# A change to a kernel

A Trainium2 kernel in raw Bass. Each change is traced through the code before it is run; then its result is given, and at the end why.

## The inputs

From the reference program:

~~~python
kernel_name = 'mk_early_fusion_d1_tok_img768_r4_9acc3d'
~~~

The reference program's inputs, by name, type and shape:

~~~text
x: float32 [8, 3, 512, 192]
txt: float32 [8, 128, 192]
L0_tok_freq_bands: float32 [6]
L0_tok_W: float32 [192, 6912]
L0_attn_Wk: float32 [192, 768]
L0_attn_Wv: float32 [192, 768]
L0_attn_Wq: float32 [4, 192, 768]
L0_attn_Wt: float32 [4, 64, 64]
L0_attn_bt: float32 [4, 64]
L0_attn_gt: float32 [4, 64]
L0_attn_betat: float32 [4, 64]
L0_attn_Wf: float32 [3072, 768]
L0_attn_bf: float32 [768]
L0_attn_gf: float32 [768]
L0_attn_betaf: float32 [768]
L0_attn_Wo: float32 [768, 192]
L0_attn_bo: float32 [192]
L0_ffn_slot_params: float32 [192, 8, 4]
L0_ffn_scale: float32 []
L0_ffn_W_down: float32 [8, 192, 24]
L0_ffn_b_down: float32 [8, 24]
L0_ffn_W_up: float32 [8, 24, 192]
L0_ffn_b_up: float32 [8, 192]
~~~

## The kernel

This version passes the check below. Parts that the changes do not touch are left out, as marked.

~~~python
from contextlib import ExitStack
import math
import concourse.bass as bass
from concourse import mybir
F32 = mybir.dt.float32
I32 = mybir.dt.int32
BF16 = mybir.dt.bfloat16
ALU = mybir.AluOpType
ACT = mybir.ActivationFunctionType
AX_X = mybir.AxisListType.X
P = 128
BATCH, NIMG, NTXT, DIM = 8, 512, 128, 192
NTOK = NIMG + NTXT
TPB = NTOK // P
TILES = BATCH * TPB
TAIL = DIM - P
# ... lines 17 to 20 left out
HALF = 256
# ... lines 22 to 25 left out
INNER = HEADS * DH
# ... lines 27 to 34 left out
def tokenizer(nc, x, txt, bands, tok_w, h, ident, staging, later_weights):
    PAIRS = BANDS // 2
    NS = COORDS // TAIL
    STEPS = 2 * PAIRS
    RING = 2
    with ExitStack() as ctx:
        def sb(name, shape, dt):
            return ctx.enter_context(nc.sbuf_tensor(name, shape, dt))
        def sem(name):
            return ctx.enter_context(nc.semaphore(name))
# ... lines 45 to 52 left out
        xt = sb("xt", [P, 2, NS, HALF], F32)
        near = sb("near", [P, NS, HALF], I32)
        feat = sb("feat", [P, RING, 2 * NS, HALF], F32)
        low = sb("f_low", [P, RING, 2 * NS, HALF], BF16)
        acc = ctx.enter_context(nc.psum_tensor("acc", [P, 2, 2, 512], F32))
        def high(r):
            return feat[:, r].bitcast(BF16)[:, :, 1::2]
        x_in = [sem(f"x_in{i}") for i in range(2)]
# ... lines 61 to 69 left out
        FIRST = ((0, 0), (1, 0), (0, 1), (0, 2), (1, 1), (1, 2))
        LATER = tuple((u, i) for u in range(2) for i in range(PAIRS))
        def at(b, p):
# ... lines 73 to 84 left out
        with nc.Block() as block:
            @block.sync
            def _(sp):
# ... lines 88 to 128 left out
            def _(pe):
# ... lines 130 to 165 left out
            def _(act):
# ... lines 167 to 216 left out
            def _(dve):
                def reduce(b, p):
# ... lines 219 to 227 left out
                    nc.vector.scalar_tensor_tensor(
# ... lines 229 to 231 left out
                        op0=ALU.mult, op1=ALU.subtract).then_inc(reduced, 1)
# ... lines 233 to 236 left out
                def lows(b, p):
# ... lines 238 to 242 left out
                    nc.vector.tensor_tensor(low[:, r], feat[:, r], high(r), ALU.subtract).then_inc(low_ready, 1)
# ... lines 244 to 247 left out
                def batch(b):
                    for p in range(STEPS):
                        if new_pair(b, p):
                            i = at(b, p)[1]
                            for part in range(2):
                                slots = slice(part * NS, (part + 1) * NS)
                                dve.wait_ge(w_hi_ready, 2 * i + part + 1)
                                nc.vector.tensor_tensor(w_b[:, i, slots, DIM:2 * DIM], w_f[i][:, slots],
                                                        w_b[:, i, slots, 0:DIM], ALU.subtract).then_inc(w_lo_ready, 1)
# ... lines 257 to 273 left out
            def _(pool):
                nc.gpsimd.memset(ident[:, :], 0.0).then_inc(zeroed, 1)
# ... lines 276 to 282 stand in the diff
        def sem(name):
            return ctx.enter_context(nc.semaphore(name))
# ... lines 285 to 289 left out
        ps_f = ctx.enter_context(nc.psum_tensor("ps_f", [P, 4, 512], F32))
        wt_in, bias_in, wo_in, small_in = (sem(n) for n in ("wt_in", "bias_in", "wo_in", "small_in"))
        halved, folded, fold_hi, fold_lo = sem("halved"), sem("folded"), sem("fold_hi"), sem("fold_lo")
        kv_hi_done, kv_lo_done, wo_hi_done, wo_lo_done = (sem(n) for n in (
            "kv_hi_done", "kv_lo_done", "wo_hi_done", "wo_lo_done"))
        bias_hi, bias_split, bias_lo, signs_done = sem("bias_hi"), sem("bias_split"), sem("bias_lo"), sem("signs_done")
        bn_done, mean_done, var_done, rstd_done = sem("bn_done"), sem("mean_done"), sem("var_done"), sem("rstd_done")
# ... lines 297 to 308 stand in the diff
                    for sign in range(2):
                        act.dma_start(w[n][:, sign, :], a[n]).then_inc(small_in, 16)
# ... lines 311 to 314 left out
                for u in range(PAIRS):
                    act.wait_ge(folded, u + 1)
                    nc.scalar.activation(w['q_hi'][:, :, u * P:(u + 1) * P],
                                         ps_f[:, u % 4, 0:2 * P].rearrange("p (n c) -> p n c", n=2),
                                         ACT.Copy).then_inc(fold_hi, 1)
                    if u == 2:
                        nc.scalar.activation(w['kv_hi'], kv_f, ACT.Copy).then_inc(kv_hi_done, 1)
                    if u == 8:
                        act.wait_ge(bias_in, 16)
                        nc.scalar.activation(w['q_lo'][TAIL:P, 1, :], bias[TAIL:P, :], ACT.Copy).then_inc(bias_hi, 1)
                    if u == 14:
                        act.wait_ge(bias_split, 1)
                        nc.scalar.activation(
# ... lines 328 to 333 stand in the diff
                act.wait_ge(small_in, 16 * 8)
            @block.gpsimd
            def _(pool):
                def rstd(k):
                    n = slice(k * PART, (k + 1) * PART)
                    pool.wait_ge(mean_done, (k + 1) * PART)
                    nc.gpsimd.tensor_tensor(stats[:, n, 1], stats[:, n, 1], eps, ALU.add).then_inc(var_done, 1)
                    pool.wait_ge(var_done, k + 1)
                    nc.gpsimd.tensor_tensor(stats[:, n, 1], stats[:, n, 1], w['half'][:, 0:PART],
                                            ALU.pow).then_inc(rstd_done, 1)
                PART = 8
                eps = w['eps'][:, 0:PART]
                nc.gpsimd.memset(w['half'][:, :], -0.5).then_inc(halved, 1)
                nc.gpsimd.memset(w['eps'][:, :], LN_EPS).then_inc(eps_set, 1)
                pool.wait_ge(halved, 1)
                pool.wait_ge(eps_set, 1)
                pool.wait_ge(kv_hi_done, 1)
                nc.gpsimd.tensor_tensor(w['kv_lo'], kv_f, w['kv_hi'], ALU.subtract).then_inc(kv_lo_done, 1)
# ... lines 352 to 354 left out
                nc.gpsimd.tensor_tensor(w['wo_lo'][:, :, :], wo_f[:, :, :], w['wo_hi'][:, :, :],
                                        ALU.subtract).then_inc(wo_lo_done, 1)
                for k in range(2, TILES // PART):
                    rstd(k)
                pool.wait_ge(rstd_done, TILES // PART)
            @block.tensor
            def _(pe):
# ... lines 362 to 370 left out
            def _(dve):
                def row_stats(n):
# ... lines 373 to 376 left out
                    for k in range(n, n + 2):
                        dve.wait_ge(bn_done, k + 1)
                        nc.vector.bn_aggr(stats[:, k, :], bn[:, k % 4, :]).then_inc(mean_done, 1)
                for n in range(0, 8, 2):
                    row_stats(n)
                for u in range(PAIRS):
                    dve.wait_ge(fold_hi, u + 1)
                    cols = slice(u * P, (u + 1) * P)
                    src = ps_f[:, u % 4, 0:2 * P].rearrange("p (n c) -> p n c", n=2)
                    nc.vector.tensor_tensor(w['q_lo'][:, 0, cols], src[:, 0], w['q_hi'][:, 0, cols], ALU.subtract)
                    nc.vector.tensor_tensor(w['q_lo'][0:TAIL, 1, cols], src[0:TAIL, 1], w['q_hi'][0:TAIL, 1, cols],
# ... lines 388 to 393 stand in the diff
                                   for v in (bias[:, :], w['q_lo'][:, 1, :]))
                        nc.vector.tensor_tensor(bias_rest[LOW:LOW + 1], next(of_head), next(of_head),
                                                ALU.subtract).then_inc(bias_split, 1)
                dve.wait_ge(small_in, 16 * 8)
# ... lines 398 to 404 stand in the diff
    PER_BATCH = WF_CHUNKS // BATCH
    KBUF = (0, 1, 2, 0, 1, 2, 0, 1, 2, 3)
    with ExitStack() as ctx:
        def sb(name, shape, dt):
# ... lines 409 to 418 stand in the diff
        v_hi = sb("v_hi", [P, 4, HH, KVW], BF16)
# ... lines 420 to 437 stand in the diff
            return (b if isinstance(b, int) else b[1]) % 2
        def last_of(b):
            return b - 1 if isinstance(b, int) else (b[0], b[1] - 1)
# ... lines 441 to 446 left out
        with nc.Block() as block:
            @block.sync
            def _(sp):
                def load(c):
                    k = c % PER_BATCH % 2
                    if c >= 2:
# ... lines 453 to 496 stand in the diff
                    for s in (kpos_lo_ready, kneg_lo_ready, v_hi_ready, v_lo_ready):
                        pe.wait_ge(s, 2 * (TPB * b + t) + hf + 1)
# ... lines 499 to 516 left out
                all_batches(pe, batch)
                for hf in range(2):
                    accumulate(BATCH - 1, TPB - 1, hf, False)
# ... lines 520 to 534 stand in the diff
                    if not (early and 2 * t + hf < 3):
                        act.wait_ge(summed, 2 * n + hf - 2)
                    src = ps_p[:, hf, 0, 0:HC].rearrange("p (h d) -> p h d", h=HH)
                    nc.scalar.activation(kf[:, m, :, 0, :], src, ACT.Relu)
                    nc.scalar.activation(kf[:, m, :, 1, :], src, ACT.Relu, scale=-1.0).then_inc(kf_ready, 1)
                    nc.scalar.activation(v_hi[:, m, :, 0:DH], ps_p[:, hf, 1, 0:HC].rearrange("p (h d) -> p h d", h=HH),
                                         ACT.Copy).then_inc(v_hi_ready, 1)
                def store_kv(of, hf):
                    b = number(of)
                    act.wait_ge(summed, 2 * TPB * b + 2 * (TPB - 1) + hf + 1)
                    nc.scalar.activation(kv_hi[:, b, hf * HH:(hf + 1) * HH, :],
                                         ps_kv[:, side(of), hf, 0:HH * KVW].rearrange("p (h d) -> p h d", h=HH),
                                         ACT.Copy).then_inc(kv_hi_ready, 1)
                def batch(of, first, last):
                    b = number(of)
                    for t in range(TPB):
                        n = TPB * b + t
                        key_features(n, t, 0, first)
# ... lines 553 to 583 stand in the diff
                    if not (early and 2 * t + hf < 3):
                        dve.wait_ge(summed, 2 * n + hf - 2)
                    nc.vector.tensor_tensor(kf_lo[:, m, :, 1, :], kf[:, m, :, 1, :], kf_hi[:, m, :, 1, :],
                                            ALU.subtract).then_inc(kneg_lo_ready, 1)
                    dve.wait_ge(v_hi_ready, 2 * n + hf + 1)
                    nc.vector.tensor_tensor(v_lo[:, m, :, 0:DH], ps_p[:, hf, 1, 0:HC].rearrange("p (h d) -> p h d", h=HH),
                                            v_hi[:, m, :, 0:DH], ALU.subtract).then_inc(v_lo_ready, 1)
                def store_kv(of, hf):
                    b = number(of)
                    dve.wait_ge(kv_hi_ready, 2 * b + hf + 1)
                    nc.vector.tensor_tensor(kv_lo[:, b, hf * HH:(hf + 1) * HH, :],
                                            ps_kv[:, side(of), hf, 0:HH * KVW].rearrange("p (h d) -> p h d", h=HH),
                                            kv_hi[:, b, hf * HH:(hf + 1) * HH, :],
                                            ALU.subtract).then_inc(kv_lo_ready, 1)
                def batch(of, first, last):
                    b = number(of)
                    for t in range(TPB):
                        n = TPB * b + t
                        halves(n, t, 0, first)
# ... lines 603 to 627 stand in the diff
            @block.gpsimd
            def _(pool):
                def batch(b, first):
                    for t in range(TPB):
                        n = TPB * b + t
                        for hf in range(2):
# ... lines 634 to 637 left out
                            nc.gpsimd.tensor_tensor(kf_lo[:, m, :, 0, :], kf[:, m, :, 0, :], kf_hi[:, m, :, 0, :],
                                                    ALU.subtract).then_inc(kpos_lo_ready, 1)
                            if t < PER_BATCH:
                                c = PER_BATCH * b + t
                                cols = slice(hf * HC, (hf + 1) * HC)
                                pool.wait_ge(wf_hi_ready, c + 1)
                                last = nc.gpsimd.tensor_tensor(w['wf_lo'][:, c, cols], wf_f[:, t % 2, cols],
                                                               w['wf_hi'][:, c, cols], ALU.subtract)
                                if hf == 1:
                                    last.then_inc(wf_lo_ready, 1)
                batch(0, True)
                with pool.Fori(1, BATCH) as b:
# ... lines 650 to 658 stand in the diff
    for name, shape in (('sl', (4, NP_)), ('sl_sq', (4, NP_)), ('wd', (2, EXPERTS, HID)), ('wu', (2, DIM)),
                        ('mask', (2, P)), ('own', (P,))):
        size = math.prod(shape)
        flat = big[:, at:at + size]
# ... lines 663 to 666 left out
        ex[name] = flat
        at += size
    return ex
def row_factors(nc, dve, ex, n, sem, base):
    root, fac = ex['root'], ex['fac']
    nc.vector.scalar_tensor_tensor(out=fac[:, n], in0=root[:, 0, n], scalar=DIM ** 0.5, in1=root[:, 1, n],
                                   op0=ALU.mult, op1=ALU.mult).then_inc(sem, 1)
    dve.wait_ge(sem, base + 1)
    nc.vector.tensor_scalar(fac[:, n], fac[:, n], L2_EPS, None, ALU.add).then_inc(sem, 1)
    dve.wait_ge(sem, base + 2)
    nc.vector.reciprocal(fac[:, n], fac[:, n]).then_inc(sem, 1)
    dve.wait_ge(sem, base + 3)
    nc.vector.tensor_tensor(fac[:, n], fac[:, n], root[:, 0, n], ALU.mult).then_inc(sem, 1)
    dve.wait_ge(sem, base + 4)
    nc.vector.scalar_tensor_tensor(out=ex['shift'][:, n], in0=ex['st'][:, n, 0], scalar=-1.0, in1=fac[:, n],
                                   op0=ALU.mult, op1=ALU.mult).then_inc(sem, 1)
def attend(nc, a, ex, w, x_kept, shared, kv_hi, kv_lo, h, ident):
# ... lines 684 to 686 left out
    NO = GH // OCT
    OC = OCT * DH
    FC = INNER // P
    HC = INNER // 2
    RING = 3
    with ExitStack() as ctx:
        def sb(name, shape, dt):
            return ctx.enter_context(nc.sbuf_tensor(name, shape, dt))
        def sem(name):
            return ctx.enter_context(nc.semaphore(name))
# ... lines 697 to 702 left out
        x = flat[:, RING * OC + INNER + OC:].bitcast(BF16).rearrange("p (k n) -> p k n", k=4)
# ... lines 704 to 716 left out
        yst = sb("y_stats", [P, 2], F32)
        ps_a = ctx.enter_context(nc.psum_tensor("ps_a", [P, 3, 512], F32))
# ... lines 719 to 725 stand in the diff
                 "y_turned ys_done ys_lo_done out_proj h_part h_done "
                 "ex_zero ex_const ex_in ex_bn ex_aggr ex_kept ex_var ex_root ex_steps").split()
        s = {n: sem("at_" + n) for n in names}
        turned = [sem(f"at_o_turned{n}") for n in range(2)]
# ... lines 730 to 732 left out
        class Tile:
            def __init__(self, t):
                self.t = t
                self.real = not isinstance(t, int) or 0 <= t < TILES
# ... lines 737 to 746 left out
        def count(tile, k, n):
            return n * tile.t + k + 1
# ... lines 749 to 782 left out
        def free_bank(eng, tile, use):
            k = USES.index(use)
            while True:
# ... lines 786 to 788 left out
                if isinstance(tile.t, int) and tile.t < -1:
                    return
                of, readers = read_after(tile, USES[k])
                if of.real:
                    for name, unit_, n in readers:
                        eng.wait_ge(s[name], count(of, unit_, n))
                    return
        KEPT = TPB * (BATCH - 1)
# ... lines 797 to 804 stand in the diff
                                        (slice(TAIL, P), 2, a['slots'][0:TAIL, 1]),
                                        (slice(TAIL, P), 3, a['slots'][0:TAIL, 0])):
                    sp.dma_start(sl[rows, k, :], source).then_inc(s["ex_in"], 16)
                sp.dma_start(wd[:, 0], a['w_down'][:, 0]).then_inc(s["ex_in"], 16)
                sp.dma_start(wd[0:TAIL, 1], a['w_down'][0:TAIL, 1]).then_inc(s["ex_in"], 16)
                sp.dma_start(wd[TAIL:TAIL + 1, 1], a['b_down'].rearrange("h n -> n h").unsqueeze(0),
# ... lines 811 to 816 left out
                for lo, hi, k in ((0, P, 0), (P, DIM, 1)):
                    sp.dma_start(wu[TAIL:TAIL + EXPERTS, 1, lo:hi],
# ... lines 819 to 822 left out
                def turn_outputs(tile, j):
                    sp.wait_ge(s["o_lo_done"], count(tile, j, NO))
                    if (n := earlier(tile, j, NO, 2)) is not None:
# ... lines 826 to 834 stand in the diff
                            load_x(t + 1)
                        turn_outputs(Tile(t), j)
            @block.tensor
# ... lines 838 to 844 stand in the diff
                    nc.tensor.matmul(out, x[:, 0], w['q_hi'][:, 0, cols], start=True, stop=False)
                    nc.tensor.matmul(out, x[:, 0], w['q_lo'][:, 0, cols], start=False, stop=False)
                    nc.tensor.matmul(out, x[:, 2], w['q_hi'][:, 0, cols], start=False, stop=False)
                    nc.tensor.matmul(out, x[:, 1], w['q_hi'][:, 1, cols], start=False, stop=False)
                    nc.tensor.matmul(out, x[:, 3], w['q_lo'][:, 1, cols], start=False,
                                     stop=True).then_inc(s["queries"], 1)
                def turn_octet(tile, j):
                    pe.wait_ge(s["q_scaled"], count(tile, j, NO))
                    if (n := earlier(tile, 2 * j, 2 * NO, 1)) is not None:
                        pe.wait_ge(s["phi_done"], n)
                    for i in range(PAIRS):
                        last = nc.tensor.transpose(
                            ps_t[:, i * P:(i + 1) * P],
                            z[:, j % 2, 2 * i:2 * i + 2].rearrange("p h d -> p (h d)"), ident[:, :])
                    last.then_inc(s["q_turned"], 1)
                def attend_octet(tile, j):
# ... lines 861 to 863 left out
                    for n in range(OCT):
                        if n % PAIRS == 0:
                            pe.wait_ge(s["phi_lo_done"], count(tile, 2 * j + n // PAIRS, 2 * NO))
# ... lines 867 to 876 left out
                def fuse(tile, j):
                    pe.wait_ge(turned[j % 2], 16 * count(tile, j // 2, NO // 2))
# ... lines 879 to 889 left out
                def turn_y(tile, n, use_tile):
                    pe.wait_ge(s["y_norm"], count(tile, 0, 1))
# ... lines 892 to 927 left out
            def _(act):
                def gelu(tile, j):
                    act.wait_ge(s["queries"], count(tile, j, NO))
# ... lines 931 to 983 left out
            def _(dve):
# ... lines 985 to 1051 left out
                    nc.vector.tensor_copy(ex['st'][:, tile.t, :], ex['now'][:, :]).then_inc(s["ex_kept"], 1)
# ... lines 1053 to 1124 left out
            def _(pool):
# ... lines 1126 to 1130 left out
                    nc.gpsimd.tensor_tensor(ssq[:, j % 2], ssq[:, j % 2], w['half'][:, 0:OCT],
                                            ALU.pow).then_inc(s["q_rstd"], 1)
# ... lines 1133 to 1139 left out
                def rstd_y(tile):
                    pool.wait_ge(s["y_aggr"], count(tile, 0, 1))
                    nc.gpsimd.tensor_tensor(yst[:, 1:2], yst[:, 1:2], w['eps'][:, 0:1], ALU.add).then_inc(s["y_var"], 1)
                    pool.wait_ge(s["y_var"], count(tile, 0, 1))
                    nc.gpsimd.tensor_tensor(yst[:, 1:2], yst[:, 1:2], w['half'][:, 0:1], ALU.pow).then_inc(s["y_rstd"], 1)
                def low_ys(tile):
                    pool.wait_ge(s["ys_done"], count(tile, 1, 2))
                    if (n := earlier(tile, 0, 1, 1)) is not None:
                        pool.wait_ge(s["out_proj"], n)
                    nc.gpsimd.tensor_tensor(ys_lo[:, :], ys, ys_hi, ALU.subtract).then_inc(s["ys_lo_done"], 1)
                def row_roots():
                    n = slice(0, KEPT)
                    var, root, half = ex['st'][:, n, 1], ex['root'], ex['half']
                    pool.wait_ge(s["ex_kept"], KEPT + 1)
                    nc.gpsimd.tensor_tensor(root[:, 0, n], var, ex['eps'][:, n], ALU.add).then_inc(s["ex_var"], 1)
                    nc.gpsimd.tensor_tensor(root[:, 1, n], var, half[:, 1, n], ALU.pow).then_inc(s["ex_root"], 1)
                    pool.wait_ge(s["ex_var"], 1)
                    nc.gpsimd.tensor_tensor(root[:, 0, n], root[:, 0, n], half[:, 0, n], ALU.pow).then_inc(s["ex_root"], 1)
                    norms = ex['sl_n'][:, :, :].rearrange("p k q -> p (k q)")
                    pool.wait_ge(s["ex_steps"], 2)
                    nc.gpsimd.tensor_tensor(norms, norms, half[:, 1, 0:4 * SLOTP], ALU.pow).then_inc(s["ex_root"], 1)
# ... lines 1161 to 1178 left out
                def slot(tile, j):
# ... lines 1180 to 1184 left out
                    if j == 4 and tile.prev().real:
                        rstd_y(tile.prev())
                    if j == 0 and tile.prev().prev().real:
# ... lines 1188 to 1193 stand in the diff
                low_ys(Tile(TILES - 1))
def soft_experts(nc, ex, out, h, ident):
    GROUPS = 2
    GB = BATCH // GROUPS
# ... lines 1198 to 1205 left out
    with ExitStack() as ctx:
        def sb(name, shape, dt=F32):
            return ctx.enter_context(nc.sbuf_tensor(name, shape, dt))
        def sem(name):
            return ctx.enter_context(nc.semaphore("ff_" + name))
        st, root, fac, shift, sl = (ex[n] for n in ("st", "root", "fac", "shift", "sl"))
        bn = sb("bn4", [P, 6])
        warm = sb("warm4", [P, 1])
        xn = sb("xn4", [P, TILES, DIM])
        xt = sb("xt4", [P, TILES // 2, 3 * P])
# ... lines 1216 to 1252 left out
        with nc.Block() as block:
            @block.sync
            def _(sp):
# ... lines 1256 to 1263 left out
            def _(pool):
# ... lines 1265 to 1275 left out
                nc.gpsimd.tensor_tensor(root[:, 1, n], st[:, n, 1], ex['half'][:, 1, n], ALU.pow).then_inc(s["roots"], 1)
                pool.wait_ge(s["var"], 1)
                nc.gpsimd.tensor_tensor(root[:, 0, n], root[:, 0, n], ex['half'][:, 0, n],
                                        ALU.pow).then_inc(s["roots"], 1)
            @block.vector
            def _(dve):
# ... lines 1282 to 1289 left out
                def normalize(pair):
                    if 2 * pair + 1 >= LAST:
                        dve.wait_ge(s["fac_steps"], 5)
                    for n in (2 * pair, 2 * pair + 1):
                        last = nc.vector.tensor_scalar(xn[:, n, :], h[:, n, :], fac[:, n:n + 1], shift[:, n:n + 1],
                                                       ALU.mult, ALU.add)
                    last.then_inc(s["xn_odd"], 1)
# ... lines 1297 to 1386 left out
            def _(act):
                def normalize(pair):
                    if 2 * pair + 1 >= LAST:
                        act.wait_ge(s["fac_steps"], 5)
                    for n in (2 * pair, 2 * pair + 1):
                        last = nc.scalar.activation(xn[:, n, :], h[:, n, :], ACT.Identity, bias=shift[:, n:n + 1],
                                                    scale=fac[:, n:n + 1])
                    last.then_inc(s["xn_even"], 1)
# ... lines 1395 to 1472 left out
            def _(pe):
                def turn_x(pair):
                    side = "odd" if pair % 2 else "even"
                    pe.wait_ge(s["xn_" + side], pair // 2 + 1)
                    if pair >= 4:
                        pe.wait_ge(s["xt_" + side], pair // 2 - 1)
                    both = xn[:, 2 * pair:2 * pair + 2, :].rearrange("p t d -> p (t d)")
                    for k in range(3):
                        last = nc.tensor.transpose(turn_bank(pair)[:, k * P:(k + 1) * P], both[:, k * P:(k + 1) * P],
                                                   ident[:, :])
                    last.then_inc(s["turned"], 1)
                def logits_of(g):
# ... lines 1485 to 1488 left out
                    for t in range(TPB):
                        for part in range(2):
                            for c in range(GB):
                                pair, odd = divmod(TPB * (GB * g + c) + t, 2)
# ... lines 1493 to 1554 left out
                def mix(g, r):
# ... lines 1556 to 1567 left out
                    for t in range(nt):
                        at = slice((t0 + t) * P, (t0 + t + 1) * P)
# ... lines 1570 to 1604 left out
def early_fusion_kernel(nc, a, out):
    with ExitStack() as ctx:
        def sb(name, shape, dt):
            return ctx.enter_context(nc.sbuf_tensor(name, shape, dt))
        h = sb("h", [P, TILES, DIM], F32)
        ident = sb("ident", [P, P], F32)
        staging = sb("staging", [P, QCOLS // P * INNER // 2], F32)
        NQ = G * HEADS // 2 * 2 * P
        wq_t = staging[:, 0:NQ].rearrange("p (n c) -> p n c", c=2 * P)
        kv_f = staging[:, NQ:NQ + 4 * INNER].rearrange("p (k c) -> p k c", k=2)
# ... lines 1615 to 1625 stand in the diff
                 'betaf': sa("betaf", [P, INNER // P], F32), 'bf': sa("bf", [P, INNER], F32),
                 'eps': sa("eps", [P, 8], F32), 'bo': sa("bo", [P, DIM], F32), 'half': sa("half", [P, TILES], F32),
                 'q_hi': sa("q_hi", [P, 2, QCOLS], BF16), 'q_lo': sa("q_lo", [P, 2, QCOLS], BF16),
# ... lines 1629 to 1638 stand in the diff
def _layout(i):
    import numpy as _np
    f = {k: _np.asarray(v) for k, v in i.items()}
    q = COORDS - TAIL
# ... lines 1643 to 1652 left out
    wq_t = _np.concatenate([wq, wq[:, :, P:]], axis=2)
# ... lines 1654 to 1688 left out
~~~

## The check

Each version is built for the chip and then run in the instruction-level simulator with its race detector on. The run must end, and the outputs must be finite and agree with the reference within bounds. A version can fail by a data race, a semaphore race, a deadlock, NaN or inf, wrong values, a read of memory that it has not written, or a refusal by the build. The simulator fills memory that was never written with NaN and refuses most reads of bytes that still belong to an earlier tile. The race detector takes semaphore waits and drains, with what follows from them, as order. Queue order serves between TensorE's matmuls and transposes, except in the row-tile case below; on another engine it does not order a compute instruction's write after an earlier compute instruction's read, whatever the distance. It also counts as data races, when nothing orders them, two engines on one PSUM bank and 32-partition quadrant, reads included; two matmuls from different row tiles of one tiling mode into one bank and quadrant; and two Pool instructions in which different Q7 cores both read or both write the same 16 partitions, the cores being counted from each operand's start partition. A wait on an engine's compute instruction covers its earlier compute instructions. Most reads of SBUF or PSUM bytes last written under another tensor's name are refused, padding included.

## Change 1, to the kernel above

~~~diff
--- before.py
+++ after.py
@@ -276,7 +276,33 @@
                 pool.wait_ge(zeroed, 1)
                 nc.gpsimd.affine_select(out=ident[:, :], in_=ident[:, :], compare_op=ALU.not_equal, fill=1.0,
                                         base=0, pattern=[[-1, P]], channel_multiplier=1).then_inc(ident_ready, 1)
-def attention_weights(nc, a, w, wq_t, kv_f, stats, h, ident):
+class KeyInputs:
+    LEAD = 3
+    RING = (0, 1, 2, 0, 1, 2, 0, 1, 2, 3)
+    PERIOD = len(RING)
+    def __init__(self, nc, sb, sem, xn):
+        self.nc = nc
+        self.xn = xn
+        self.xs = sb("x_halves", [P, 2, 3 * P], BF16)
+        self.xt = sb("x_turned", [P, 4, 3, P], BF16)
+        self.norm, self.high, self.low, self.kept = (sem("x_" + n) for n in ("norm", "high", "low", "kept"))
+        self.turned = [sem(f"x_turned{n}") for n in range(4)]
+    def place(self, half, k):
+        half, k = half + k // self.PERIOD, k % self.PERIOD
+        return self.RING[k], self.RING.count(self.RING[k]) * half + self.RING[:k].count(self.RING[k])
+    def normalize(self, h, stats, n):
+        self.nc.vector.tensor_scalar(self.xn[:, :], h[:, n, :], stats[:, n, 0:1], stats[:, n, 1:2],
+                                     ALU.subtract, ALU.mult).then_inc(self.norm, 1)
+    def high_half(self, x):
+        self.nc.scalar.activation(self.xs[:, x, 0:DIM], self.xn[:, :], ACT.Copy).then_inc(self.high, 1)
+    def low_half(self, x):
+        self.nc.vector.tensor_tensor(self.xs[:, x, 2 * P:3 * P], self.xn[:, 0:P], self.xs[:, x, 0:P], ALU.subtract)
+        self.nc.vector.tensor_tensor(self.xs[:, x, DIM:2 * P], self.xn[:, P:DIM], self.xs[:, x, P:DIM],
+                                     ALU.subtract).then_inc(self.low, 1)
+    def turn(self, sp, n):
+        at, _ = self.place(n // self.PERIOD, n % self.PERIOD)
+        sp.dma_start(self.xt[:, at], self.xs[:, n % 2, :], transpose=True).then_inc(self.turned[at], 16)
+def attention_weights(nc, a, w, wq_t, kv_f, x, stats, h, ident):
     with ExitStack() as ctx:
         def sb(name, shape, dt):
             return ctx.enter_context(nc.sbuf_tensor(name, shape, dt))
@@ -297,12 +323,18 @@
         eps_set = sem("eps_set")
         LOW = 96
         PAIRS = G * HEADS // 2
+        FIRST = 17
         with nc.Block() as block:
             @block.sync
             def _(sp):
                 sp.dma_start(wt[:, :, :], a['wt_diag']).then_inc(wt_in, 16)
                 sp.dma_start(bias[TAIL:P, :], a['bias_rows']).then_inc(bias_in, 16)
                 sp.dma_start(wo_f[:, :, :], a['wo']).then_inc(wo_in, 16)
+                for n in range(x.LEAD):
+                    sp.wait_ge(x.low, n + 1)
+                    x.turn(sp, n)
+                for n in range(x.LEAD):
+                    sp.wait_ge(x.turned[n], 16)
             @block.scalar
             def _(act):
                 for n in ('gt', 'betat'):
@@ -328,6 +360,12 @@
                             w['q_lo'][LOW:LOW + 1, 1, :].rearrange("p (g h d) -> p g h d", g=G, h=HEADS),
                             bias_rest[LOW:LOW + 1].unsqueeze(2).broadcast_to([1, G, HEADS, DH]),
                             ACT.Copy).then_inc(bias_lo, 1)
+                    if FIRST <= u < FIRST + x.LEAD:
+                        n = u - FIRST
+                        act.wait_ge(x.norm, n + 1)
+                        if n >= 2:
+                            act.wait_ge(x.turned[n - 2], 16)
+                        x.high_half(n % 2)
                     if u == 4:
                         act.wait_ge(wo_in, 16)
                         nc.scalar.activation(w['wo_hi'][:, :, :], wo_f[:, :, :], ACT.Copy).then_inc(wo_hi_done, 1)
@@ -388,6 +426,16 @@
                                             ALU.subtract).then_inc(fold_lo, 1)
                     if 8 + 2 * u < TILES:
                         row_stats(8 + 2 * u)
+                    if FIRST < u <= FIRST + x.LEAD:
+                        n = u - FIRST - 1
+                        dve.wait_ge(x.high, n + 1)
+                        x.low_half(n % 2)
+                    if FIRST <= u < FIRST + x.LEAD:
+                        n = u - FIRST
+                        dve.wait_ge(rstd_done, 1)
+                        if n:
+                            dve.wait_ge(x.low, n)
+                        x.normalize(h, stats, n)
                     if u == 12:
                         dve.wait_ge(bias_hi, 1)
                         of_head = (v[LOW:LOW + 1].rearrange("p (g h d) -> p g h d", g=G, h=HEADS)[:, :, 0, :]
@@ -398,7 +446,7 @@
                 for n, sign in (('gt', 0), ('betat', 1)):
                     nc.vector.tensor_scalar(w[n][:, sign, :], w[n][:, sign, :], -1.0, None,
                                             ALU.mult).then_inc(signs_done, 1)
-def keys_and_values(nc, a, w, x_kept, wf_f, kv_hi, kv_lo, stats, h, ident):
+def keys_and_values(nc, a, w, x, x_kept, wf_f, kv_hi, kv_lo, stats, h, ident):
     HH = HEADS // 2
     HC = HH * DH
     WF_CHUNKS = QCOLS // P
@@ -409,10 +457,7 @@
             return ctx.enter_context(nc.sbuf_tensor(name, shape, dt))
         def sem(name):
             return ctx.enter_context(nc.semaphore(name))
-        xn = sb("xn", [P, DIM], F32)
         none_yet = sb("none_yet", [P, 2], F32)
-        xs = sb("x_halves", [P, 2, 4 * P], BF16)
-        xt = sb("x_turned", [P, 2, 3, P], BF16)
         kf = sb("kf", [P, 4, HH, 2, DH], F32)
         kf_hi = kf[:, :, :, :, :].bitcast(BF16)[:, :, :, :, 1::2]
         kf_lo = sb("kf_lo", [P, 4, HH, 2, DH], BF16)
@@ -420,18 +465,18 @@
         v_lo = sb("v_lo", [P, 4, HH, KVW], BF16)
         ps_p = ctx.enter_context(nc.psum_tensor("ps_p", [P, 2, 2, 512], F32))
         ps_kv = ctx.enter_context(nc.psum_tensor("ps_kv", [P, 2, 2, 512], F32))
-        ones_set, x_norm, xh_ready, xl_ready = (sem(n) for n in ("ones_set", "x_norm", "xh_ready", "xl_ready"))
-        turned, kept = ([sem(f"x_{name}{n}") for n in range(2)] for name in ("turned", "kept"))
+        ones_set = sem("ones_set")
         projected, kf_ready, kpos_lo_ready, kneg_lo_ready, v_hi_ready, v_lo_ready = (sem(n) for n in (
             "projected", "kf_ready", "kpos_lo_ready", "kneg_lo_ready", "v_hi_ready", "v_lo_ready"))
         summed, kv_hi_ready, kv_lo_ready = sem("summed"), sem("kv_hi_ready"), sem("kv_lo_ready")
         wf_in = [sem(f"wf_in{i}") for i in range(2)]
         wf_hi_ready, wf_lo_ready = sem("wf_hi_ready"), sem("wf_lo_ready")
         wf = a['wf']
-        def halved(b, t):
+        def parity(b, t):
+            return (TPB * (b if isinstance(b, int) else b[1]) + t) % 2
+        def place(b, t):
             half, odd = (b // 2, b % 2) if isinstance(b, int) else b
-            k = TPB * odd + t
-            return k % 2, TPB * half + k // 2
+            return x.place(half, TPB * odd + t)
         def number(b):
             return b if isinstance(b, int) else 2 * b[0] + b[1]
         def side(b):
@@ -453,44 +498,51 @@
                         sp.wait_ge(wf_lo_ready, c // PER_BATCH * PER_BATCH + (0, -1, 1)[c % PER_BATCH])
                     sp.dma_start(wf_f[:, k, :], wf[c]).then_inc(wf_in[k], 16)
                 def turn_x(n):
-                    sp.wait_ge(xl_ready, n + 1)
-                    if n >= 2:
-                        sp.wait_ge(projected, 2 * n - 2)
-                    sp.dma_start(xt[:, n % 2], xs[:, n % 2, 0:3 * P], transpose=True).then_inc(turned[n % 2], 16)
-                    sp.dma_start(x_kept[n], xs[:, n % 2, :]).then_inc(kept[n % 2], 16)
+                    sp.wait_ge(x.low, n + 1)
+                    last = max((m for m in range(n) if x.RING[m % x.PERIOD] == x.RING[n % x.PERIOD]), default=None)
+                    if last is not None:
+                        sp.wait_ge(projected, 2 * last + 2)
+                        sp.wait_ge(x.kept, 16 * (last + 1))
+                    x.turn(sp, n)
+                def keep_x(n):
+                    at, uses = x.place(n // x.PERIOD, n % x.PERIOD)
+                    sp.wait_ge(x.turned[at], 16 * uses + 16)
+                    if n:
+                        sp.wait_ge(x.kept, 16 * n)
+                    sp.dma_start(x_kept[n], x.xt[:, at].rearrange("p k n -> p (k n)")).then_inc(x.kept, 16)
                 load(0)
                 load(1)
-                for n in range(2):
-                    turn_x(n)
+                keep_x(0)
                 for n in range(TILES):
                     b, t = divmod(n, TPB)
-                    if n + 2 < TILES:
-                        turn_x(n + 2)
+                    if n + 1 < TILES:
+                        keep_x(n + 1)
+                    if n + x.LEAD < TILES:
+                        turn_x(n + x.LEAD)
                     if t == 1:
                         load(PER_BATCH * b + 2)
                     if t == 4 and b + 1 < BATCH:
                         for k in range(2):
                             load(PER_BATCH * (b + 1) + k)
-                for k in range(2):
-                    sp.wait_ge(kept[k], 16 * TILES // 2)
+                sp.wait_ge(x.kept, 16 * TILES)
             @block.tensor
             def _(pe):
                 def project(b, t, hf, early):
                     n = TPB * number(b) + t
-                    x, uses = halved(b, t)
+                    at, uses = place(b, t)
                     if hf == 0:
-                        pe.wait_ge(turned[x], 16 * uses + 16)
+                        pe.wait_ge(x.turned[at], 16 * uses + 16)
                     if not early:
                         pe.wait_ge(kf_ready, 2 * n + hf - 1)
                         pe.wait_ge(v_lo_ready, 2 * n + hf - 1)
                     for kv in range(2):
                         cols = slice(kv * INNER + hf * HC, kv * INNER + (hf + 1) * HC)
                         out = ps_p[:, hf, kv, 0:HC]
-                        nc.tensor.matmul(out, xt[:, x, 0], w['kv_hi'][:, 0, cols], start=True, stop=False)
-                        nc.tensor.matmul(out, xt[:, x, 0], w['kv_lo'][:, 0, cols], start=False, stop=False)
-                        nc.tensor.matmul(out, xt[:, x, 2], w['kv_hi'][:, 0, cols], start=False, stop=False)
-                        nc.tensor.matmul(out, xt[:, x, 1], w['kv_hi'][:, 1, cols], start=False, stop=False)
-                        last = nc.tensor.matmul(out, xt[:, x, 1], w['kv_lo'][:, 1, cols], start=False, stop=True)
+                        nc.tensor.matmul(out, x.xt[:, at, 0], w['kv_hi'][:, 0, cols], start=True, stop=False)
+                        nc.tensor.matmul(out, x.xt[:, at, 0], w['kv_lo'][:, 0, cols], start=False, stop=False)
+                        nc.tensor.matmul(out, x.xt[:, at, 2], w['kv_hi'][:, 0, cols], start=False, stop=False)
+                        nc.tensor.matmul(out, x.xt[:, at, 1], w['kv_hi'][:, 1, cols], start=False, stop=False)
+                        last = nc.tensor.matmul(out, x.xt[:, at, 1], w['kv_lo'][:, 1, cols], start=False, stop=True)
                     last.then_inc(projected, 1)
                 def accumulate(of, t, hf, first_batch):
                     b = number(of)
@@ -520,15 +572,10 @@
             @block.scalar
             def _(act):
                 def high_x(b, t):
-                    n = TPB * number(b) + t
-                    x, uses = halved(b, t)
-                    act.wait_ge(x_norm, n + 1)
-                    if not (isinstance(b, int) and n < 2):
-                        act.wait_ge(turned[x], 16 * uses)
-                        act.wait_ge(kept[x], 16 * uses)
-                    nc.scalar.activation(xs[:, x, 0:P], xn[:, 0:P], ACT.Copy)
-                    nc.scalar.activation(xs[:, x, P:].rearrange("p (k c) -> p k c", k=3)[:, 0:3:2, 0:TAIL],
-                                         xn[:, P:DIM].unsqueeze(1).broadcast_to([P, 2, TAIL]), ACT.Copy).then_inc(xh_ready, 1)
+                    act.wait_ge(x.norm, TPB * number(b) + t + 1)
+                    at, uses = place(b, t - 2)
+                    act.wait_ge(x.turned[at], 16 * uses + 16)
+                    x.high_half(parity(b, t))
                 def key_features(n, t, hf, early):
                     m = KBUF[2 * t + hf]
                     act.wait_ge(projected, 2 * n + hf + 1)
@@ -553,31 +600,24 @@
                         if t < 2 and not first:
                             store_kv(last_of(of), t)
                         key_features(n, t, 1, first)
-                        if not (last and t >= TPB - 3):
-                            high_x(of, t + 3)
+                        if not (last and t >= TPB - x.LEAD):
+                            high_x(of, t + x.LEAD)
                         if t < PER_BATCH:
                             act.wait_ge(wf_in[t % 2], 16 * b + 16 if t == 1 else 32 * b + 8 * t + 16)
                             nc.scalar.activation(w['wf_hi'][:, PER_BATCH * b + t, :], wf_f[:, t % 2, :],
                                                  ACT.Copy).then_inc(wf_hi_ready, 1)
-                act.wait_ge(ones_set, 12)
-                for t in range(3):
-                    high_x(0, t)
+                act.wait_ge(ones_set, 8)
                 all_batches(act, batch)
                 store_kv(BATCH - 1, 0)
                 store_kv(BATCH - 1, 1)
             @block.vector
             def _(dve):
                 def normalize(n):
-                    if not (isinstance(n, int) and n == 0):
-                        dve.wait_ge(xl_ready, n)
-                    nc.vector.tensor_scalar(xn[:, :], h[:, n, :], stats[:, n, 0:1], stats[:, n, 1:2],
-                                            ALU.subtract, ALU.mult).then_inc(x_norm, 1)
+                    dve.wait_ge(x.low, n)
+                    x.normalize(h, stats, n)
                 def low_x(b, t):
-                    x, _ = halved(b, t)
-                    dve.wait_ge(xh_ready, TPB * number(b) + t + 1)
-                    nc.vector.tensor_tensor(xs[:, x, 2 * P:3 * P], xn[:, 0:P], xs[:, x, 0:P], ALU.subtract)
-                    nc.vector.tensor_tensor(xs[:, x, P + TAIL:2 * P], xn[:, P:DIM], xs[:, x, P:P + TAIL],
-                                            ALU.subtract).then_inc(xl_ready, 1)
+                    dve.wait_ge(x.high, TPB * number(b) + t + 1)
+                    x.low_half(parity(b, t))
                 def halves(n, t, hf, early):
                     m = KBUF[2 * t + hf]
                     dve.wait_ge(kf_ready, 2 * n + hf + 1)
@@ -603,25 +643,16 @@
                         if t < 2 and not first:
                             store_kv(last_of(of), t)
                         halves(n, t, 1, first)
-                        if not (last and t >= TPB - 3):
-                            low_x(of, t + 3)
-                        if not (last and t >= TPB - 4):
-                            normalize(n + 4)
+                        if not (last and t >= TPB - x.LEAD):
+                            low_x(of, t + x.LEAD)
+                        if not (last and t >= TPB - x.LEAD - 1):
+                            normalize(n + x.LEAD + 1)
                 for t_, v in ((v_hi, 1.0), (v_lo, 0.0)):
                     for m in range(4):
                         nc.vector.memset(t_[:, m, :, DH:KVW], v).then_inc(ones_set, 1)
-                for x in range(2):
-                    nc.vector.memset(xs[:, x, 3 * P + TAIL:], 0.0).then_inc(ones_set, 1)
-                dve.wait_ge(ones_set, 10)
-                for x in range(2):
-                    nc.vector.memset(xs[:, x, 3 * P + TAIL:].rearrange("p (k c) -> p k c", k=2)[:, :, 0:1],
-                                     1.0).then_inc(ones_set, 1)
                 for hf in range(2):
                     nc.vector.memset(none_yet[:, hf:hf + 1], 0.0).then_inc(kv_lo_ready, 1)
-                for n in range(3):
-                    normalize(n)
-                    low_x(0, n)
-                normalize(3)
+                normalize(x.LEAD)
                 all_batches(dve, batch)
                 store_kv(BATCH - 1, 0)
                 store_kv(BATCH - 1, 1)
@@ -650,9 +681,11 @@
                     batch(b, False)
 def expert_tiles(sb):
     big = sb("ex_big", [P, 2 * INNER], F32)
+    small = sb("ex_small", [P, 6 * TILES], F32)
     ex = {'bn': sb("ex_bn", [P, 6], F32), 'now': sb("ex_now", [P, 2], F32), 'st': sb("ex_st", [P, TILES, 2], F32),
-          'root': sb("ex_root", [P, 2, TILES], F32), 'fac': sb("ex_fac", [P, TILES], F32),
-          'shift': sb("ex_shift", [P, TILES], F32), 'half': sb("ex_half", [P, 2, TILES], F32),
+          'root': small[:, 0:2 * TILES].rearrange("p (k n) -> p k n", k=2), 'fac': small[:, 2 * TILES:3 * TILES],
+          'shift': small[:, 3 * TILES:4 * TILES], 'half': small[:, 4 * TILES:].rearrange("p (k n) -> p k n", k=2),
+          'xn': small[:, 0:DIM],
           'eps': sb("ex_eps", [P, TILES], F32), 'scale': sb("ex_scale", [P, 1], F32),
           'sl_n': sb("ex_slots_norm", [P, 4, SLOTP], F32), 'staged': big[:, :].rearrange("p (k c) -> p k c", k=2)}
     at = 0
@@ -719,7 +752,7 @@
         ps_t = ctx.enter_context(nc.psum_tensor("ps_t3", [P, 512], F32))
         ps_o = ctx.enter_context(nc.psum_tensor("ps_o", [P, 2, 512], F32))
         ps_y = ctx.enter_context(nc.psum_tensor("ps_y", [P, 2, 512], F32))
-        names = ("x_in "
+        names = ("x_in x_ones "
                  "queries gelu_done q_sum centered squared q_ssq_s q_var q_rstd q_scaled "
                  "q_turned phi_done phi_lo_done attended den_done rec_done o_done "
                  "o_hi_done o_lo_done fused y_moved y_bn_s y_aggr y_var y_rstd y_norm "
@@ -797,8 +830,15 @@
         with nc.Block() as block:
             @block.sync
             def _(sp):
+                def load_x(t):
+                    if t:
+                        sp.wait_ge(s["queries"], NO * t)
+                    kept = x_kept[t].rearrange("p (k n) -> p k n", k=3)
+                    sp.dma_start(x[:, 0:3], kept).then_inc(s["x_in"], 16)
+                    sp.dma_start(x[0:TAIL, 3], kept[0:TAIL, 1]).then_inc(s["x_in"], 16)
                 sl, wd, wu = ex['sl'], ex['wd'], ex['wu']
-                sp.dma_start(x[:, :, :], x_kept[0], transpose=True).then_inc(s["x_in"], 16)
+                sp.wait_ge(s["x_ones"], 1)
+                load_x(0)
                 sp.wait_ge(s["ex_zero"], 1)
                 for rows, k, source in ((slice(0, P), 0, a['slots'][:, 0]), (slice(0, TAIL), 1, a['slots'][0:TAIL, 1]),
                                         (slice(0, TAIL), 2, a['slots'][TAIL:P, 0]),
@@ -826,9 +866,6 @@
                         sp.wait_ge(s["fused"], n)
                     sp.dma_start(ot[:, j % 2].rearrange("p k i n -> p (k i) n"),
                                  oh[:, j % 2].rearrange("p k c -> p (k c)"), transpose=True).then_inc(turned[j % 2], 16)
-                def load_x(t):
-                    sp.wait_ge(s["queries"], NO * t)
-                    sp.dma_start(x[:, :, :], x_kept[t], transpose=True).then_inc(s["x_in"], 16)
                 for t in range(TILES):
                     for j in range(NO):
                         if j == 0 and t + 1 < TILES:
@@ -838,7 +875,8 @@
             def _(pe):
                 def queries(tile, j, use_tile):
                     if j == 0:
-                        pe.wait_ge(s["x_in"], 16 * count(tile, 0, 1))
+                        pe.wait_ge(s["x_in"], 32 * count(tile, 0, 1))
+                        pe.wait_ge(s["x_ones"], 3)
                     free_bank(pe, use_tile, f"oct{j}")
                     out = ps_a[:, bank[f"oct{j}"], 0:OC]
                     cols = slice(j * OC, (j + 1) * OC)
@@ -1188,6 +1226,11 @@
                         low_ys(tile.prev().prev())
                     if tile.real:
                         low_phi(tile, j)
+                nc.gpsimd.memset(x[:, 3], 0.0).then_inc(s["x_ones"], 1)
+                pool.wait_ge(s["x_ones"], 1)
+                for row in (TAIL, 96):
+                    nc.gpsimd.memset(x[row:row + 1, 3], 1.0).then_inc(s["x_ones"], 1)
+                    pool.wait_ge(s["x_ones"], 2 + (row - TAIL) // 32)
                 nc.gpsimd.memset(ex['sl'][:, :, :], 0.0).then_inc(s["ex_zero"], 1)
                 expert_constants()
                 all_slots(pool, slot)
@@ -1615,11 +1658,11 @@
         tokenizer(nc, a['x'], a['txt'], a['bands'], a['tok_w'], h, ident, staging,
                   [(wq_t, a['wq_t']), (kv_f, a['kv_w'])])
         ex = expert_tiles(sb)
-        x_kept = nc.dram_tensor("x_kept", (TILES, P, 4 * P), BF16, kind="Internal").ap()
+        x_kept = nc.dram_tensor("x_kept", (TILES, P, 3 * P), BF16, kind="Internal").ap()
         with ExitStack() as attn:
             def sa(name, shape, dt):
                 return attn.enter_context(nc.sbuf_tensor(name, shape, dt))
-            stats = sa("stats", [P, TILES, 2], F32)
+            stats = ex['st']
             kv_hi = sa("kvs_hi", [P, BATCH, HEADS, KVW], BF16)
             kv_lo = sa("kvs_lo", [P, BATCH, HEADS, KVW], BF16)
             w = {'gt': sa("gt", [P, 2, G], F32), 'betat': sa("betat", [P, 2, G], F32), 'gf': sa("gf", [P, INNER // P], F32),
@@ -1629,10 +1672,13 @@
                  'wo_hi': sa("wo_hi", [P, INNER // P, DIM], BF16), 'wo_lo': sa("wo_lo", [P, INNER // P, DIM], BF16)}
             shared = sa("shared", [P, 2, 2 * INNER], F32)
             w['kv_hi'], w['kv_lo'] = (shared[:, n].bitcast(BF16).rearrange("p (k c) -> p k c", k=2) for n in range(2))
-            attention_weights(nc, a, w, wq_t, kv_f, stats, h, ident)
             w['wf_hi'] = staging[:, :].bitcast(BF16).rearrange("p (c n) -> p c n", n=INNER)
             w['wf_lo'] = sa("wf_lo", [P, QCOLS // P, INNER], BF16)
-            keys_and_values(nc, a, w, x_kept, ex['staged'], kv_hi, kv_lo, stats, h, ident)
+            with ExitStack() as keys:
+                x = KeyInputs(nc, lambda *v: keys.enter_context(nc.sbuf_tensor(*v)),
+                              lambda name: keys.enter_context(nc.semaphore(name)), ex['xn'])
+                attention_weights(nc, a, w, wq_t, kv_f, x, stats, h, ident)
+                keys_and_values(nc, a, w, x, x_kept, ex['staged'], kv_hi, kv_lo, stats, h, ident)
             attend(nc, a, ex, w, x_kept, shared, kv_hi, kv_lo, h, ident)
         soft_experts(nc, ex, out, h, ident)
 _OUTS = [((8, 640, 192), 'float32')]
~~~

### Trace

1. The hunks, in order:
   - `KeyInputs`: `xs` [P,2,384] BF16, `xt` [P,4,3,P] BF16, `xn` by reference, semaphores norm/high/low/kept and `turned[0..3]`; ring (0,1,2,0,1,2,0,1,2,3).
   - `attention_weights`: SP turns tiles 0..2; ACT and DVE do normalize/high/low at u = 17..20.
   - `keys_and_values`: loses `xn`, `xs`, `xt`, five semaphore names; `place`, `parity`; SP `turn_x`/`keep_x`; `project`; `high_x`, `low_x`, `normalize`; `ones_set` 12 to 8.
   - `expert_tiles`: root/fac/shift/half/xn become views of `ex_small` [P,240].
   - `attend`: `x_ones`, two plain DMAs per `load_x`, Pool memsets of `x[:, 3]`.
   - Top level: `x_kept` rows of 384, `stats = ex['st']`, `wf_lo` allocated before `attention_weights`.

2. Does the u range reach 20? `load(PER_BATCH * b + 2)` plus loads of k = 0,1 give PER_BATCH = 3, so WF_CHUNKS = 24 and QCOLS = 3072. `q_hi` columns `u * P` then give PAIRS = 24. u = 20 exists.

3. Prologue by hand. u=17: ACT raises `fold_hi` to 18 and then waits norm ≥ 1; DVE needs only `fold_hi` ≥ 18, waits `rstd_done` ≥ 1, normalizes tile 0. u=18: ACT does the fold copy, waits norm ≥ 2; DVE waits high ≥ 1, `low_half(0)`, waits low ≥ 1, normalizes tile 1. u=19: ACT needs norm 3 and `turned[0]` ≥ 16; SP issued that turn after low ≥ 1. u=20: DVE `low_half(0)` for tile 2. `rstd(0)` needs `mean_done` 8, which the four `row_stats` calls give before the loop. The call of `rstd(0)` is in lines left out, but the printed loop starts at k=2 and the final wait expects all five. No cycle.

4. Is `xn` overwritten early? `normalize(n)` waits low ≥ n; that increment sits on the second subtract, whose wait covers the first, and both follow `high`. `low_half` reads `xn` after high, and ACT had waited norm. Is `xs` overwritten under the DMA? Tile 2's `high_half(0)` waits `turned[0]` ≥ 16, and DVE's half follows through `high`. Columns of `xs`: 0:192 by ACT, 192:256 and 256:384 by DVE, so all 384 are written before the transpose. Source [P,384] into [P,3,P] gives block 0 high, block 1 high tail then low tail, block 2 low: the former layout.

5. `place` in the main part. `high_x(of, t+3)` writes tile n+3 and calls `place(b, t+1)`, tile n+1, the previous user of that `xs` parity. First: tile 3, k=1, slot 1, uses 0, `turned[1]` ≥ 16. Odd batch, t=4: k=10, hence half+1, slot 0, uses 3·half+3, which is tile 0 of the next half. Slot 3: k=9, uses = half. `parity` with odd=1: (5+t)%2 agrees with SP's `n % 2`, since 10·half is even.

6. Can the ring slot be overwritten? `turn_x(13)`: slot 0, last = 10, waits `projected` ≥ 22 and `kept` ≥ 176. `turn_x(10)`: last = 6, waits 14 and 112. `turn_x(9)`: no previous user. `turn_x(39)`: last = 29. Both readers, PE and the keep DMA, are covered. `keep_x(n)` waits `kept` ≥ 16n, so only one keep DMA is in flight and no partial counts mix. A second use of `turned[at]` is issued only after the first was waited for by `keep_x`.

7. Deadlock in the loop? SP iteration n=1 reaches `load(2)` after `turn_x(4)`, which needs low 5 and projected 4. ACT does `high_x` for tile 4 at t=1, before it waits at t=2 for chunk 2; that needs norm 5, given by `normalize(4)` at DVE's t=0. `normalize(3)` precedes the batches. Last: `n + x.LEAD < 40` stops turns at tile 39, and ACT/DVE skip `t >= 2` in the last batch. Final `kept` is 640. `ones_set` has 2·4 = 8 increments against the wait of 8; any other waiter on it would be in lines left out.

8. `x` in `attend`: `x[:, 3]` is zeroed by Pool (x_ones 1), waited, then row 64 (2), waited, row 96 (3). Without waits, one-row operands starting at 64 would pair core 0 with partition 64 that another core zeroed; the Trainium skill says consecutive Pool instructions are no barrier between cores. Each wait stands between them. SP waits x_ones ≥ 1 before its DMA to rows 0:64, disjoint from rows 64 and 96. PE waits x_ones ≥ 3 and `x_in` ≥ 32(t+1), the full total of two DMAs per tile; the skill notes that only full counts prove landing for DMAs sharing a semaphore. `load_x(t)` waits `queries` NO·t, so no later load adds early. Block 3 equals the old one: high tail, ones at 64 and 96, zeros elsewhere. Pool's memsets are its first work, so SP's first wait resolves.

9. Aliases. `xn` is columns 0:192 of `ex_small`, over root, fac, shift and 32 columns of half. Are constants lost? `expert_constants()` runs on Pool in `attend`, after the last `xn` use, under the same tensor name. `ex['st']` holds row stats until `keys_and_values` ends; `attend` then writes tile values with `ex['now']` before `row_roots`, which waits `ex_kept`.

10. Space. NQ + 4·INNER fitting in `staging` needs 6144 + 4·INNER ≤ 12·INNER; INNER = 768 with HEADS 12, G 4, DH 64 is the fitting choice. Keys phase: old `stats`, `xn`, `xs`, `xt` are 320+768+2048+1536 = 4672 bytes; the new two are 4608. That phase does not grow. Attention phase gains `wf_lo` (24·768·2 = 36864) and 4608. It must then hold its locals where the keys phase holds kf 12288, kf_lo 6144, v_hi and v_lo about 3120 each: about 24680. Visible locals: wo_f 4608, bias 3072·4 = 12288, small ones about 1100; about 6600 bytes remain for `wt`. Its shape is left out; [P,G,P] would be 2048. The total cannot be settled from printed lines, and nothing printed shows overflow.

11. Weighing: every traced wait closes. The riskiest new access is the transpose into a reused `xt` slot, closed by `sp.wait_ge(projected, 2 * last + 2)` with the `kept` wait. The residual risk is SBUF space in the attention phase. The forecast is a pass.

Verdict before the run: it passes the check (chance of passing: 77 in 100).

### Result

The version passed the check.

## Why change 1 passed

A near version deadlocked:

~~~text
DeadlockException: Deadlock detected!
simulate(): machine quiescent with 11 timeline(s) still parked — deadlock:
  Core 0: SP waits for an instruction of its own.
  The program has branches, so an instruction said to be still to come may never run.
  Core 0: SP is stuck at I-2616 (DmaTransposeAnt, kernel.py:304): x_kept (Sem128) is 0 and must be >= 16. SP I-2618 (DMACopy, kernel.py:512) would add 16, but comes 1 instruction after this wait, on the same engine; 39 more instructions would add to it.
[cut]
~~~

From that version to this one:

~~~diff
--- before.py
+++ after.py
@@ -513,6 +513,9 @@
                 load(0)
                 load(1)
+                keep_x(0)
                 for n in range(TILES):
                     b, t = divmod(n, TPB)
+                    if n + 1 < TILES:
+                        keep_x(n + 1)
                     if n + x.LEAD < TILES:
                         turn_x(n + x.LEAD)
@@ -522,5 +525,4 @@
                         for k in range(2):
                             load(PER_BATCH * (b + 1) + k)
-                    keep_x(n)
                 sp.wait_ge(x.kept, 16 * TILES)
             @block.tensor
~~~

The easiest place to break is SP's order of `keep_x` and `turn_x`. `turn_x(n)` runs `sp.wait_ge(x.kept, 16 * (last + 1))` before it reuses a ring slot, and SP itself issues the DMA that raises `kept`. For `turn_x(3)`, slot 0 was last used by tile 0, so the wait is `kept` ≥ 16.

In the near version `keep_x(n)` closed the loop body, so at n = 0 `turn_x(3)` came before `keep_x(0)`. The message shows exactly this: SP stuck at a DmaTransposeAnt, `x_kept` 0 and needed 16, with the DMACopy that would add 16 one instruction later on SP. The 39 others are the remaining keeps of 40 tiles.

Here `keep_x(0)` precedes the loop and `keep_x(n + 1)` precedes `turn_x(n + x.LEAD)`. RING reuses a slot no sooner than 3 tiles later, so turning tile n+3 needs at most `keep_x(n)`, already issued. `keep_x(n + 1)` needs the turn of tile n+1, issued two iterations earlier or in the prologue. The rule is from the code and the message: a queue cannot pass a wait whose only increments come later on it.

On a chip. No chip run of this version is shown, and a pass in the simulator leaves that open.

The trace in hindsight. The forecast rested on step 6, which covers both readers of a ring slot, and step 7, the deadlock test. Step 7 is incomplete: "turn_x(4), which needs low 5 and projected 4" leaves out `kept` ≥ 32, and no step tested whether `keep_x` is issued before the `turn_x` that waits for it, the fault of the near version. Step 11 cites "with the `kept` wait" as protection only.

Step 3 rested on the unprinted call of `rstd(0)`, step 7 on unseen `ones_set` waiters, and step 10 on unprinted `bias` and `wt` shapes. The pass settles these for the check: the build found space and the run ended.

To carry over. When a DMA queue waits for a slot's reader that the same queue issues, run the first reuse by hand and check that the reader's DMA stands before that wait in the queue's order.
